# A change to a kernel

A Trainium2 kernel in raw Bass for eight cores. Each change is traced through the code before it is run; then its result is given, and at the end why.

## The inputs

The reference program's inputs, by name, type and shape, before any split over the cores:

~~~text
L0_attn_x: float32 [4, 2048, 2048]
L0_attn_Wq: float32 [2048, 2048]
L0_attn_bq: float32 [2048]
L0_attn_Wk: float32 [2048, 2048]
L0_attn_bk: float32 [2048]
L0_attn_Wv: float32 [2048, 2048]
L0_attn_bv: float32 [2048]
L0_attn_Wp: float32 [2048, 2048]
L0_attn_bp: float32 [2048]
L0_ffn_shared_w1: float32 [2, 2048, 1408]
L0_ffn_shared_b1: float32 [2, 1408]
L0_ffn_shared_w2: float32 [2, 1408, 2048]
L0_ffn_shared_b2: float32 [2, 2048]
L0_ffn_routed_w1: float32 [16, 2048, 1408]
L0_ffn_routed_b1: float32 [16, 1408]
L0_ffn_routed_w2: float32 [16, 1408, 2048]
L0_ffn_routed_b2: float32 [16, 2048]
L0_ffn_centroids: float32 [16, 2048]
L0_ffn_bias: float32 [16]
~~~

## The kernel

This version passes the check below. Parts that the changes do not touch are left out, as marked.

~~~python
import contextlib
import math
import numpy as np
import ml_dtypes
import concourse.bass as bass
import concourse.mybir as mybir
from concourse.bass_utils import run_bass_kernel_spmd
from concourse.alu_op_type import AluOpType
F32 = mybir.dt.float32
I32 = mybir.dt.int32
U32 = mybir.dt.uint32
IOFF = bass.IndirectOffsetOnAxis
BF16 = mybir.dt.bfloat16
AF = mybir.ActivationFunctionType
AX = mybir.AxisListType.X
ALU = AluOpType
BF = ml_dtypes.bfloat16
B, S, DM, H, HD = 4, 2048, 2048, 16, 128
NCH = DM // 128
LCH = 16
OWN = 8
SCALE = 1.0 / math.sqrt(2048.0)
EPS = 1e-5
DFF = 1408
FCH = DFF // 128
NRT = 16
NEG = -1.0e30
PIECE = 2048
NPC = 2 * FCH
NBLK = 3 * NRT
NSLOT = NBLK * 128
SKIP = 65536.0
F_TILES = [(0, 256), (256, 512), (512, 768), (768, 1024), (1024, 1280), (1280, 1408)]
NW1 = len(F_TILES)
TILES = (0, 7, 1, 6, 2, 5, 3, 4)
STEPS = H * OWN
ATT_PASSES = 93
def wplan():
    plan = []
    for h in range(H):
        plan.append((("wq", h), NCH * 128))
    for h in range(H):
        plan.append((("wk", h), NCH * 128))
    for s in range(4):
        plan.append((("wv", s), NCH * 512))
    for e in range(2):
        for ft, (f0, f1) in enumerate(F_TILES):
            plan.append((("w1", e, ft), NCH * (f1 - f0)))
    for dt in range(4):
        plan.append((("wp", dt), NCH * 512))
        plan.append((("w2", dt), 2 * FCH * 512))
    return plan
RC = {}
RC_N = 0
# ... lines 55 to 58 left out
def rconst():
    e = np.arange(16.0)
    rows = {"e16": e, "t8": 128.0 * np.arange(8), "x5": np.arange(5.0), "e3": 3 * e, "e384": 384 * e,
            "c80": (384 * e[:, None] + 384 + 128 * np.arange(5.0)[None, :]).reshape(-1),
            "j2": np.array([1.0, 2.0]), "f32": np.repeat(e, 2), "piece": 128.0 * np.arange(NPC)}
    out = np.zeros((128, RC_N), np.float32)
    for name, (a, b) in RC.items():
        out[:, a:b] = np.arange(128.0)[:, None] if name == "pcol" else rows[name][None, :]
    return out
WPLAN = wplan()
WOFFS = {}
# ... lines 70 to 73 left out
WTOTAL = _cur
def _lhsT_slab(W, c0, c1):
    K = W.shape[0] // 128
    return np.ascontiguousarray(
        W.reshape(K, 128, W.shape[1])[:, :, c0:c1].transpose(1, 0, 2).reshape(128, -1)
    )
# ... lines 80 to 104 left out
def pack_routed(inp):
    w1 = np.asarray(inp["L0_ffn_routed_w1"], np.float32)
    w2 = np.asarray(inp["L0_ffn_routed_w2"], np.float32)
    out = np.empty((NRT, NPC, 128, PIECE), np.float32)
    flat = w1.reshape(NRT, NCH, 128, DFF).transpose(0, 2, 1, 3).reshape(NRT, 128, FCH, PIECE)
    out[:, :FCH] = flat.transpose(0, 2, 1, 3)
    out[:, FCH:] = w2.reshape(NRT, FCH, 128, DM)
    return out.reshape(NRT * NPC * 128, PIECE)
def expert_passes():
    out = []
    for e in range(NRT):
        b = 3 * e
        out += [("L1", b, ()), ("L1", b + 1, (("HT", b), ("X", b + 2))), ("L1", b + 2, (("HT", b + 1),))]
        more = e + 1 < NRT
        out += [("L2", b, (("HT", b + 2),) + ((("X", b + 3),) if more else ()))]
        out += [("L2", b + 1, (("X", b + 4),) if more else ()), ("L2", b + 2, ())]
    return out
L1_COLS = ((0, 512), (512, 1024), (1024, 1408))
L1_LAST = tuple(-(-(i + 1) * PIECE // DFF) - 1 for i in range(FCH))
ROWS = {"L1": NCH, "L2": FCH}
QUARTERS = {"L1": (0, 4, 8, 12), "L2": (0, 3, 6, 9)}
MID_ROWS = {"L1": (6, 10), "L2": (4, 8)}
def shared_stage():
    att = []
    for s in range(STEPS + 2):
        att += [("S", s), ("T", s - 1), ("A", s - 2)]
    out = []
    for p, (what, b, mids) in enumerate(expert_passes()):
        for r in range(ROWS[what]):
            if r in QUARTERS[what]:
                q = 4 * p + QUARTERS[what].index(r)
                out += [op for k, op in enumerate(att) if k * 4 * ATT_PASSES // len(att) == q]
            if r in MID_ROWS[what] and MID_ROWS[what].index(r) < len(mids):
                out.append(mids[MID_ROWS[what].index(r)])
            out.append(("row", what, b, r))
        out.append(("end", what, b))
    return out
STAGE = shared_stage()
def tile_of(s):
    t = TILES[s % OWN]
    return s // OWN, t, t + 1
def score_groups(s):
    n = 256 * tile_of(s)[2]
    return [(c, min(c + 512, n)) for c in range(0, n, 512)]
def block_groups(s):
    n = 2 * tile_of(s)[2]
    return [(c, min(c + 8, n)) for c in range(0, n, 8)]
def step_ok(s):
    return 0 <= s < STEPS
def bank_table():
    held = [0] * 8
    table = {}
    def put(key, bank):
        held[bank] += 1
        table[key] = (bank, held[bank])
# ... lines 160 to 168 left out
    ring = (2, 3, 4, 7)
# ... lines 170 to 175 left out
    for h in range(H):
        for i in range(4):
            put(("K", h, i), i)
        if h == 1:
            put(("rank",), 5)
            put(("count",), 6)
    for s in range(4):
        for c in range(LCH):
            put(("V", s, c), 4 + c % 4)
    for n in range(2 * FCH):
        for t in range(2):
            put(("h", n, t), 2 * (n % 2) + t)
    for b in range(2):
        for i in range(2):
            put(("X", b, i), 5 + i)
    moe = small = 0
    for ev_ in STAGE:
        kind = ev_[0]
        keys = []
        if kind == "S" and step_ok(ev_[1]):
            keys = [("S", ev_[1], g) for g in range(len(score_groups(ev_[1])))]
        elif kind == "T" and step_ok(ev_[1]):
            keys = [("T", ev_[1], g) for g in range(len(block_groups(ev_[1])))]
        elif kind == "A" and step_ok(ev_[1]):
            keys = [("A", ev_[1])]
        elif kind in ("X", "HT"):
            keys = [ev_ + (i,) for i in range(2)]
        for key in keys:
            put(key, 5 + small % 3)
            small += 1
        if kind == "row" and ev_[3] == 0:
            for i in range(3 if ev_[1] == "L1" else 4):
                put(ev_[1:3] + (i,), moe % 5)
                moe += 1
# ... lines 210 to 215 left out
def build_nc():
    nc = bass.Bass("TRN2", target_bir_lowering=False)
    d_x = nc.dram_tensor("xin", [LCH, 128, DM], F32, kind="ExternalInput").ap()
    d_w = nc.dram_tensor("wstream", [WTOTAL], F32, kind="ExternalInput").ap()
    d_bqt = nc.dram_tensor("bqt", [128, H], F32, kind="ExternalInput").ap()
    d_bkt = nc.dram_tensor("bkt", [128, H], F32, kind="ExternalInput").ap()
    d_bvt = nc.dram_tensor("bvt", [128, H], F32, kind="ExternalInput").ap()
    d_b1t = nc.dram_tensor("b1t", [128, 2 * FCH], F32, kind="ExternalInput").ap()
    d_b1r = nc.dram_tensor("b1r", [NRT, DFF], F32, kind="ExternalInput").ap()
    d_wr = nc.dram_tensor("wrouted", [NRT * NPC * 128, PIECE], F32, kind="ExternalInput").ap()
    d_rc = nc.dram_tensor("rconst", [128, RC_N], F32, kind="ExternalInput").ap()
    d_cb = nc.dram_tensor("cbf", [128, 3, 128], BF16, kind="ExternalInput").ap()
    d_tok = nc.dram_tensor("tokid", [128, OWN], I32, kind="ExternalInput").ap()
    d_tabi = nc.dram_tensor("tabinit", [NSLOT, 8], I32, kind="ExternalInput").ap()
    d_bgr = nc.dram_tensor("bgrep", [128, NRT], F32, kind="ExternalInput").ap()
    d_b2s = nc.dram_tensor("b2s", [19, DM], F32, kind="ExternalInput").ap()
    d_cen = nc.dram_tensor("cen", [NRT, DM], F32, kind="ExternalInput").ap()
    d_idf = nc.dram_tensor("identf", [128, 128], F32, kind="ExternalInput").ap()
    d_mk = nc.dram_tensor("pairmask", [128, 256], BF16, kind="ExternalInput").ap()
    d_y = nc.dram_tensor("y", [1024, DM], F32, kind="ExternalOutput").ap()
    d_xn = nc.dram_tensor("xnrows", [1024, DM], BF16).ap()
    d_tab = nc.dram_tensor("slots", [NSLOT, 8], I32).ap()
    d_q = nc.dram_tensor("qheads", [H, 128, 1024], BF16).ap()
    d_k = nc.dram_tensor("kheads", [H, 128, 2048], BF16).ap()
    d_v = nc.dram_tensor("vheads", [H, 128, 2048], BF16).ap()
    d_o = nc.dram_tensor("oheads", [H, 128, 1024], BF16).ap()
    d_b3 = nc.dram_tensor("biasparts", [NRT * 3, DFF], BF16).ap()
    d_h = nc.dram_tensor("hidden", [2 * FCH, 128, 1024], BF16).ap()
    def wsrc(key):
        off, n = WOFFS[key]
        return d_w[off:off + 128 * n].rearrange("(p x) -> p x", p=128)
    probe = nc.alloc_sbuf_tensor("base_probe", [128, 32], F32)
    BASE = nc.lookup_mloc(probe).addr + 32
    END = 229376 - 64
    cur = [BASE]
    def alloc(name, shape, dtype):
        off = cur[0]
        per = int(np.prod(shape[1:])) * mybir.dt.size(dtype)
        cur[0] = (off + per + 31) & ~31
        assert cur[0] <= END, (name, cur[0] - END)
        return nc.alloc_sbuf_tensor_at(name, shape, dtype, offset=off)
    def area(offset, size):
        cur[0] = S0 + offset
        return S0 + offset + size
# ... lines 260 to 282 left out
    xnf_own = alloc("xnf_own", [128, NCH, 1024], BF16)
# ... lines 284 to 292 left out
    SG = alloc("SG", [128, OWN, NRT], F32)
    M8 = alloc("M8", [128, OWN, 8], F32)
    IX = alloc("IX", [128, OWN, 8], U32)
# ... lines 296 to 304 left out
    DD = alloc("DD", [128, NRT, 5], F32)
# ... lines 306 to 316 left out
    kst = [alloc("kst%d" % i, [128, 8, 2, 128], BF16) for i in range(2)]
    area(77824, 65536)
    wvs = [alloc("wvs%d" % i, [128, NCH, 512], BF16) for i in range(2)]
    vst = [alloc("vst%d" % i, [128, 4, LCH, 128], BF16) for i in range(2)]
    area(147456, 14080)
    b1f = alloc("b1f", [NRT, DFF], F32)
    b1p = [alloc("b1p%d" % i, [NRT, DFF], BF16) for i in range(3)]
    area(182272, 20480)
    w1r = [alloc("w1r%d" % i, [128, NCH, 256], BF16) for i in range(2)]
    hst = [alloc("hst%d" % i, [128, 1024], BF16) for i in range(2)]
    area(32768, 90112)
    wreg = [alloc("wreg%d" % r, [128, FCH * PIECE], BF16) for r in range(2)]
    xg = [alloc("xg%d" % i, [128, DM], BF16) for i in range(2)]
# ... lines 330 to 334 left out
    vb = [alloc("vb%d" % i, [128, LCH, 128], BF16) for i in range(2)]
    hpre = alloc("hpre", [128, DFF], BF16)
    assert cur[0] <= S0 + 182272, cur[0] - S0
    end = area(0, 32768)
    yb = [alloc("yb%d" % i, [128, DM], F32) for i in range(2)]
    scob, prob, atT = [None, None], [None, None], [None, None]
    scob[1] = alloc("scob1", [128, 2048], F32)
    prob[1] = alloc("prob1", [128, 2048], BF16)
    atT[1] = alloc("atT1", [128, 16, 128], BF16)
    assert cur[0] == end
    area(182272, 21000)
    scob[0] = alloc("scob0", [128, 1024], F32)
    prob[0] = alloc("prob0", [128, 1024], BF16)
    atT[0] = alloc("atT0", [128, 8, 128], BF16)
    ost = [alloc("ost%d" % i, [128, 1024], BF16) for i in range(2)]
    hT = [alloc("hT%d" % i, [128, FCH, 128], BF16) for i in range(3)]
    area(0, 16384)
    ys = [alloc("ys%d" % j, [128, 512], F32) for j in range(OWN)]
    oTb = alloc("oTb", [128, 6, 1024], BF16)
    G2 = alloc("G2", [32, 1024], F32)
    hb = alloc("hb", [128, 2 * FCH, 1024], BF16)
    wps, w2s = [None, None], [None, None]
    wps[1] = alloc("wps1", [128, NCH, 512], BF16)
    w2s[0] = alloc("w2s0", [128, 2 * FCH, 512], BF16)
# ... lines 359 to 361 left out
    end = area(153344, 20480)
# ... lines 363 to 367 left out
    ps = [stack.enter_context(nc.psum_tensor("psF%d" % i, [128, 512], F32)) for i in range(8)]
    def sem(name):
        return stack.enter_context(nc.semaphore(name))
    def sems(name, n):
        return [sem("%s%d" % (name, i)) for i in range(n)]
# ... lines 373 to 378 left out
    s_rank, s_rt, s_pay = sem("masks"), sem("route"), sem("payload")
    s_tabi, s_tab, s_tabs, s_widx = sem("tabinit"), sem("tab"), sem("tabs"), sem("widx")
    s_wr, s_qst, s_kst = sems("wring", 4), sems("qst", 2), sems("kst", 2)
    s_wv, s_vst, s_w1, s_hst = sems("wv", 2), sems("vst", 2), sems("w1_", 2), sems("hst", 2)
    s_qb, s_kb, s_vb, s_ost = sems("qb", 2), sems("kb", 2), sems("vb", 2), sems("ost", 2)
# ... lines 384 to 387 left out
    s_b1f, s_b1p, s_b3 = sem("b1f"), sem("b1parts"), sem("b3")
    s_out = sem("yadd")
# ... lines 390 to 392 left out
    G = bank_table()
    N_ROUTE = 87
    N_CONST = 10
    def xtile(blk):
        return (xnf_own if blk % 2 == 0 else xnf_sib), (blk // 2) * 128
    def prog_tensor(pe):
        def wait_bank(key):
            b, n = G[key]
            if n > 1:
                pe.wait_ge(ev[b], n - 1)
            return ps[b], mm[b]
        def wait_moved(key):
            b, n = G[key]
            pe.wait_ge(ev[b], n)
        def turn(key, src, c0, c1):
            p, done = wait_bank(key)
            pb = p[:].bitcast(BF16)
            for c in range(c0, c1):
                m = pe.transpose(pb[:, (c - c0) * 128:(c - c0 + 1) * 128], src[:, c * 128:(c + 1) * 128],
                                 cb[:, 2, :])
            m.then_inc(done, 1)
# ... lines 414 to 433 left out
        for dc in range(NCH):
# ... lines 435 to 490 left out
                    m = pe.matmul(p[:], xt[:, dc, xo:xo + 128], wvs[s % 2][:, dc, :],
                                  start=(dc == 0), stop=(dc == NCH - 1))
                m.then_inc(done, 1)
        for e in range(2):
            for ft, (f0, f1_) in enumerate(F_TILES):
                w = e * NW1 + ft
                pe.wait_ge(s_w1[w % 2], 16 * (w // 2 + 1))
                for f in range(f0 // 128, f1_ // 128):
                    n, o = e * FCH + f, f * 128 - f0
                    p0, done0 = wait_bank(("h", n, 0))
                    p1, done1 = wait_bank(("h", n, 1))
                    for dc in range(NCH):
                        m0 = pe.matmul(p0[:], w1r[w % 2][:, dc, o:o + 128], xnf_own[:, dc, 0:512],
                                       start=(dc == 0), stop=(dc == NCH - 1))
                        m1 = pe.matmul(p1[:], w1r[w % 2][:, dc, o:o + 128], xnf_own[:, dc, 512:1024],
                                       start=(dc == 0), stop=(dc == NCH - 1))
                    m0.then_inc(done0, 1)
                    m1.then_inc(done1, 1)
        def turn_x(b):
            pe.wait_ge(s_xg[b % 2], 16 * (b // 2 + 1))
            for i in range(2):
                turn(("X", b, i), xg[b % 2], 8 * i, 8 * i + 8)
        def turn_h(b):
            for i in range(3):
                wait_moved(("L1", b, i))
            for i in range(2):
                turn(("HT", b, i), hpre, 8 * i, min(8 * i + 8, FCH))
        def scores(s):
            h, t, pairs = tile_of(s)
            if s % OWN == 0:
                pe.wait_ge(s_qb[h % 2], 16 * (h // 2 + 1))
                pe.wait_ge(s_kb[h % 2], 16 * (h // 2 + 1))
            groups = score_groups(s)
            for g, (c0, c1) in enumerate(groups):
                last = g == len(groups) - 1
                p, done = wait_bank(("S", s, g))
                m = pe.matmul(p[:, 0:c1 - c0], qb[h % 2][:, t * 128:(t + 1) * 128], kb[h % 2][:, c0:c1],
                              start=True, stop=not last)
                if last:
                    m = pe.matmul(p[:, c1 - c0 - 256:c1 - c0], cb[:, 2, :], mk[:], start=False, stop=True)
                m.then_inc(done, 1)
        def turn_p(s):
            pe.wait_ge(s_prob, s + 1)
            for g, (c0, c1) in enumerate(block_groups(s)):
                turn(("T", s, g), prob[s % 2], c0, c1)
        def values(s):
            h, t, pairs = tile_of(s)
            if s % OWN == 0:
                pe.wait_ge(s_vb[h % 2], 16 * (h // 2 + 1))
            for g in range(len(block_groups(s))):
                wait_moved(("T", s, g))
            p, done = wait_bank(("A", s))
            for c in range(2 * pairs):
                m = pe.matmul(p[:, 0:128], vb[h % 2][:, c, :], atT[s % 2][:, c, :],
                              start=(c == 0), stop=(c == 2 * pairs - 1))
            m.then_inc(done, 1)
        def wait_piece(layer, b, i):
            pe.wait_ge(s_pw[layer][i], 16 * (3 * (b // 3) + b % 3 + 1))
        def row_1(b, dc):
            if dc == 0:
# ... lines 551 to 554 left out
                else:
                    pe.wait_ge(s_b1[b % 4], 16 * len([a for a in range(b % 4, b + 1, 4) if a % 3]))
            for i in range(FCH):
                if dc * DFF <= i * PIECE < (dc + 1) * DFF or (dc == 0 and i == 0):
# ... lines 559 to 592 left out
        for at in STAGE:
            kind = at[0]
            if kind == "row":
                (row_1 if at[1] == "L1" else row_2)(at[2], at[3])
            elif kind == "X":
                turn_x(at[1])
            elif kind == "HT":
                turn_h(at[1])
            elif kind == "S" and step_ok(at[1]):
                scores(at[1])
            elif kind == "T" and step_ok(at[1]):
                turn_p(at[1])
            elif kind == "A" and step_ok(at[1]):
                values(at[1])
        for i in range(2):
# ... lines 608 to 634 left out
    def prog_scalar(act):
        def wait_full(key):
            b, n = G[key]
            act.wait_ge(mm[b], n)
            return ps[b], ev[b]
        def wait_ended(key):
            b, n = G[key]
            act.wait_ge(mm[b], n)
        def move_hi(k):
            p, done = wait_full(("hi", k, 0))
            xt, col = (xnf_own if k < OWN else xnf_sib), (k % OWN) * 128
            act.activation(xt[:, 0:8, col:col + 128], p[:].bitcast(BF16).rearrange("p (c t) -> p c t", c=8),
                           AF.Copy).then_inc(done, 1)
        def move_q(h):
            if h >= 2:
                act.wait_ge(s_qst[h % 2], 16 * (h // 2))
            for g in range(2):
                p, done = wait_full(("Q", h, g))
                act.activation(qst[h % 2][:, g * 512:(g + 1) * 512], p[:], AF.Identity,
                               bias=bqt[:, h:h + 1]).then_inc(done, 1)
# ... lines 655 to 698 left out
        for h in range(H):
            if h >= 2:
                act.wait_ge(s_kst[h % 2], 16 * (h // 2))
            for i in range(4):
                p, done = wait_full(("K", h, i))
                g = 4 * (i % 2)
                act.activation(kst[h % 2][:, g:g + 4, i // 2, :], p[:].rearrange("p (j x) -> p j x", j=4),
                               AF.Identity, bias=bkt[:, h:h + 1]).then_inc(done, 1)
        for i in range(2):
            act.wait_ge(s_qst[i], 16 * (H // 2))
        for n in range(2 * FCH):
            if n >= 2:
                act.wait_ge(s_hst[n % 2], 16 * (n // 2))
            for t in range(2):
                p, done = wait_full(("h", n, t))
                act.activation(hst[n % 2][:, t * 512:(t + 1) * 512], p[:], AF.Relu,
                               bias=b1t[:, n:n + 1]).then_inc(done, 1)
        def move_x(b):
            p, done = wait_full(("X", b, 0))
            act.activation(xT[b % 2][:, 0:8, :].rearrange("p c t -> p (c t)"), p[:].bitcast(BF16),
                           AF.Copy).then_inc(done, 1)
        def move_h(b):
            p, done = wait_full(("HT", b, 0))
            act.activation(hT[b % 3][:, 0:8, :].rearrange("p c t -> p (c t)"), p[:].bitcast(BF16),
                           AF.Relu).then_inc(done, 1)
        def move_scores(s):
            if s >= 2:
                act.wait_ge(s_exp, s - 1)
            for g, (c0, c1) in enumerate(score_groups(s)):
                p, done = wait_full(("S", s, g))
                act.activation(scob[s % 2][:, c0:c1], p[:, 0:c1 - c0], AF.Identity,
                               scale=SCALE).then_inc(done, 1)
        def exponentials(s):
            n = 256 * tile_of(s)[2]
            act.wait_ge(s_max, s + 1)
            if s >= 2:
                for g in range(len(block_groups(s - 2))):
                    wait_ended(("T", s - 2, g))
            act.activation(prob[s % 2][:, 0:n], scob[s % 2][:, 0:n], AF.Exp, bias=amx[:, s % 4, 0:1],
                           scale=1.0, accum_out=amx[:, s % 4, 1:2]).then_inc(s_exp, 1)
        def move_p(s):
            for g, (c0, c1) in enumerate(block_groups(s)):
                if g == 1:
                    if s >= 2:
                        wait_ended(("A", s - 2))
                    p, done = wait_full(("T", s, g))
                    act.activation(atT[s % 2][:, c0:c1, :].rearrange("p c t -> p (c t)"),
                                   p[:].bitcast(BF16)[:, 0:(c1 - c0) * 128], AF.Copy).then_inc(done, 1)
        def move_o(s):
            h, t, pairs = tile_of(s)
            if h >= 2 and s % OWN == 0:
                act.wait_ge(s_ost[h % 2], 16 * (h // 2))
            p, done = wait_full(("A", s))
            act.activation(ost[h % 2][:, t * 128:(t + 1) * 128], p[:, 0:128], AF.Identity,
                           bias=bvt[:, h:h + 1]).then_inc(done, 1)
        def move_y(b):
            if b >= 2:
                act.wait_ge(s_out, 16 * (b - 1))
            for i in (0, 2):
                p, done = wait_full(("L2", b, i))
                act.activation(yb[b % 2][:, i * 512:(i + 1) * 512], p[:], AF.Copy,
                               scale=tabs[:, b, 1:2].bitcast(F32)).then_inc(done, 1)
        move_x(0)
        move_x(1)
        for i in range(2):
            act.wait_ge(s_hst[i], 16 * FCH)
        act.wait_ge(s_tabs, 16)
        for at in STAGE:
            kind = at[0]
            if kind == "X":
                move_x(at[1])
            elif kind == "HT":
                move_h(at[1])
            elif kind == "S" and step_ok(at[1]):
                move_scores(at[1])
            elif kind == "T" and step_ok(at[1]):
                move_p(at[1])
            elif kind == "A":
                if step_ok(at[1]):
                    move_o(at[1])
# ... lines 779 to 782 left out
    def route(dve):
        done = [0]
        def then(step):
            done[0] += 1
            step.then_inc(s_rt, 1)
            dve.wait_ge(s_rt, done[0])
        def const(name):
            return rc[:, RC[name][0]:RC[name][1]]
        def flat(t, n):
            return t[:, 0:n]
        def row(i):
            return rv[:, i, :]
        def over(ap, a, b):
            return ap.unsqueeze(2).to_broadcast([128, a, b])
        def times(ap, a, b):
            return ap.unsqueeze(1).to_broadcast([128, a, b])
# ... lines 799 to 845 left out
        P = DD[:].rearrange("p e x -> p (e x)")
# ... lines 847 to 898 left out
    def prog_vector(dve):
        def wait_full(key):
            b, n = G[key]
            dve.wait_ge(mm[b], n)
            return ps[b], ev[b]
        def wait_ended(key):
            b, n = G[key]
            dve.wait_ge(mm[b], n)
        def move_hi(k):
            p, done = wait_full(("hi", k, 1))
            xt, col = (xnf_own if k < OWN else xnf_sib), (k % OWN) * 128
            dve.tensor_copy(xt[:, 8:16, col:col + 128],
                            p[:].bitcast(BF16).rearrange("p (c t) -> p c t", c=8)).then_inc(done, 1)
        def move_lo(j):
            if j >= 2:
                wait_ended(("g", j - 2))
            for i in range(2):
                p, done = wait_full(("lo", j, i))
                dve.tensor_copy(lofm[j % 2][:, 8 * i:8 * i + 8, :].rearrange("p c t -> p (c t)"),
                                p[:].bitcast(BF16)).then_inc(done, 1)
        dve.memset(pay[:], 0).then_inc(s_pay, 1)
        dve.wait_ge(s_const, N_CONST * 16)
        for k in range(LCH):
# ... lines 922 to 931 left out
            dve.wait_ge(s_mv, k + 1)
            dve.tensor_scalar(vt[:, sb, 0:1], mv[:, sb, 1:2], EPS, None, ALU.add).then_inc(s_var, 1)
            dve.wait_ge(s_rstd, k + 1)
            if k < OWN:
                dve.tensor_scalar(stab[:, j, 0:1], vt[:, sb, 2:3], 1.0, None, ALU.add).then_inc(s_shift, 1)
                dve.scalar_tensor_tensor(stab[:, j, 1:2], mv[:, sb, 0:1], -1.0, vt[:, sb, 2:3],
                                         ALU.mult, ALU.mult).then_inc(s_shift, 1)
# ... lines 939 to 966 left out
        for j in range(OWN):
            dve.max(out=M8[:, j, :], in_=SG[:, j, :]).then_inc(s_gate, 1)
        for j in range(OWN):
            dve.wait_ge(s_gate, 2 + j)
# ... lines 971 to 983 left out
        for s in range(4):
            if s >= 2:
                dve.wait_ge(s_vst[s % 2], 16)
            for c in range(LCH):
                p, done = wait_full(("V", s, c))
                dve.tensor_copy(vst[s % 2][:, :, c, :], p[:].rearrange("p (h x) -> p h x", h=4)).then_inc(done, 1)
        for i in range(2):
            dve.wait_ge(s_vst[i], 16 * 2)
        for i in range(2):
            dve.memset(xg[i][:], 0.0).then_inc(s_widx, 1)
# ... lines 994 to 996 left out
        def move_x(b):
            p, done = wait_full(("X", b, 1))
            dve.tensor_copy(xT[b % 2][:, 8:16, :].rearrange("p c t -> p (c t)"),
                            p[:].bitcast(BF16)).then_inc(done, 1)
        def move_h(b):
            n = FCH - 8
            p, done = wait_full(("HT", b, 1))
            dve.tensor_scalar(hT[b % 3][:, 8:FCH, :].rearrange("p c t -> p (c t)"),
                              p[:].bitcast(BF16)[:, 0:n * 128], 0.0, None, ALU.max).then_inc(done, 1)
        def maxima(s):
            for g in range(len(score_groups(s))):
                b, n = G["S", s, g]
                dve.wait_ge(ev[b], n)
            dve.reduce_max(amx[:, s % 4, 0:1], scob[s % 2][:, 0:256 * tile_of(s)[2]], axis=AX,
                           negate=True).then_inc(s_max, 1)
        def divide(s):
            n = 256 * tile_of(s)[2]
            dve.wait_ge(s_exp, s + 1)
            dve.reciprocal(amx[:, s % 4, 2:3], amx[:, s % 4, 1:2]).then_inc(s_rsum, 1)
            dve.wait_ge(s_rsum, s + 1)
            dve.tensor_scalar(prob[s % 2][:, 0:n], prob[s % 2][:, 0:n], amx[:, s % 4, 2:3], None,
                              ALU.mult).then_inc(s_prob, 1)
        def move_p(s):
            c0, c1 = block_groups(s)[0]
            if s >= 2:
                wait_ended(("A", s - 2))
            p, done = wait_full(("T", s, 0))
            dve.tensor_copy(atT[s % 2][:, c0:c1, :].rearrange("p c t -> p (c t)"),
                            p[:].bitcast(BF16)[:, 0:(c1 - c0) * 128]).then_inc(done, 1)
        def move_1(b):
            if b > 0:
                wait_ended(("HT", b - 1, 1))
            for i, (c0, c1) in enumerate(L1_COLS):
                p, done = wait_full(("L1", b, i))
                dve.tensor_copy(hpre[:, c0:c1], p[:, 0:c1 - c0]).then_inc(done, 1)
        def move_y(b):
            if b >= 2:
                dve.wait_ge(s_out, 16 * (b - 1))
            for i in (1, 3):
                p, done = wait_full(("L2", b, i))
                dve.tensor_scalar(yb[b % 2][:, i * 512:(i + 1) * 512], p[:],
                                  tabs[:, b, 1:2].bitcast(F32), None, ALU.mult).then_inc(done, 1)
        move_x(0)
        move_x(1)
        wait_ended(("h", 2 * FCH - 1, 1))
        for i in range(2):
            dve.wait_ge(s_hst[i], 16 * FCH)
        dve.wait_ge(s_tabs, 16)
        for at in STAGE:
            kind = at[0]
            if kind == "X":
                move_x(at[1])
            elif kind == "HT":
                move_h(at[1])
            elif kind == "S" and step_ok(at[1] - 1):
# ... lines 1052 to 1070 left out
    def prog_gpsimd(pool):
        def wait_done(key):
            b, n = G[key]
            pool.wait_ge(mm[b], n)
        def load_ring(i):
            key = ("wq", i) if i < H else ("wk", i - H)
            pool.dma_start(out=wring[i % 4][:].rearrange("p c x -> p (c x)"),
                           in_=wsrc(key)).then_inc(s_wr[i % 4], 16)
        def load_v(s):
            pool.dma_start(out=wvs[s % 2][:].rearrange("p c x -> p (c x)"),
                           in_=wsrc(("wv", s))).then_inc(s_wv[s % 2], 16)
        def load_1(w):
            f0, f1_ = F_TILES[w % NW1]
            pool.dma_start(out=w1r[w % 2][:, :, 0:f1_ - f0],
                           in_=wsrc(("w1", w // NW1, w % NW1)).rearrange("p (c x) -> p c x", c=NCH)
                           ).then_inc(s_w1[w % 2], 16)
        def load_piece(u, i):
            row = ((u // 2) * NPC + (u % 2) * FCH + i) * 128
            pool.dma_start(out=wreg[u % 2][:, i * PIECE:(i + 1) * PIECE],
                           in_=d_wr[row:row + 128, :]).then_inc(s_pw[u % 2][i], 16)
        for i in range(2 * H):
            if i >= 4:
# ... lines 1093 to 1099 left out
        load_v(1)
        pool.wait_ge(s_rt, N_ROUTE)
        pool.wait_ge(s_tabi, 16)
        for a in range(OWN * 4):
            pool.indirect_dma_start(out=d_tab, out_offset=IOFF(ap=sidx[:, a:a + 1], axis=0),
                                    in_=pay[:, a, :], in_offset=None).then_inc(s_tab, 16)
        wait_done(("K", H - 1, 3))
        load_1(0)
        load_1(1)
        for s in (2, 3):
            wait_done(("V", s - 2, LCH - 1))
            load_v(s)
        wait_done(("V", 3, LCH - 1))
        for i in range(2):
            pool.wait_ge(s_kst[i], 16 * (H // 2))
            pool.wait_ge(s_vst[i], 16 * 2)
        for w in range(2, 2 * NW1):
            e, ft = (w - 2) // NW1, (w - 2) % NW1
            wait_done(("h", e * FCH + F_TILES[ft][1] // 128 - 1, 1))
            load_1(w)
            for x in (2 * w - 4, 2 * w - 3):
                load_piece(x // FCH, x % FCH)
        for x in (20, 21):
            load_piece(x // FCH, x % FCH)
        last_token = pool.to_reg(1023)
        last_row = pool.to_reg(NRT * NPC * 128 - 1)
        def gather_x(b):
            if b >= 2:
                wait_done(("X", b - 2, 1))
            pool.indirect_dma_start(out=xg[b % 2][:], out_offset=None, in_=d_xn,
                                    in_offset=IOFF(ap=tabs[:, b, 0:1], axis=0),
                                    bounds_check=last_token, oob_is_err=False).then_inc(s_xg[b % 2], 16)
        def gather_b1(b):
            if b >= 4:
                wait_done(("L1", b - 4, 2))
            f = 2 * (b // 3) + b % 3 - 1
            pool.indirect_dma_start(out=b3s[b % 4][:], out_offset=None, in_=d_b3,
                                    in_offset=IOFF(ap=b1idx[0:3, f:f + 1], axis=0)
                                    ).then_inc(s_b1[b % 4], 16)
        def add_y(b):
            for i in range(4):
                bank, n = G["L2", b, i]
                pool.wait_ge(ev[bank], n)
            if b > 0:
                pool.wait_ge(s_out, 16 * b)
            pool.indirect_dma_start(out=d_y, out_offset=IOFF(ap=tabs[:, b, 0:1], axis=0), in_=yb[b % 2][:],
                                    in_offset=None, bounds_check=last_token, oob_is_err=False,
                                    compute_op=ALU.add).then_inc(s_out, 16)
        pool.wait_ge(s_b3, 16 * 3)
        pool.wait_ge(s_widx, 3)
        pool.wait_ge(s_tabs, 16)
        for i in range(2):
# ... lines 1152 to 1154 left out
        gather_x(1)
        gather_b1(1)
        gather_b1(2)
        gather_x(2)
        gather_x(3)
        passed = None
        for what, b, mids in expert_passes():
            layer, j = (0 if what == "L1" else 1), b % 3
            u = 2 * (b // 3) + layer
            for i in range(FCH):
                if i < FCH - 1:
                    pool.wait_ge(s_used[layer], (FCH - 1) * b + i + 1)
                else:
                    wait_done((what, b, 2 if layer == 0 else 3))
                if j < 2:
                    f = 2 * (b // 3) + j
                    piece = layer * FCH + i
                    pool.indirect_dma_start(out=wreg[layer][:, i * PIECE:(i + 1) * PIECE], out_offset=None,
                                            in_=d_wr, in_offset=IOFF(ap=widx[:, f, piece:piece + 1], axis=0),
                                            bounds_check=last_row,
                                            oob_is_err=False).then_inc(s_pw[layer][i], 16)
                if j < 2 and 1 <= u < 2 * NRT - 1 and i % 2 == 1 and i < 2 * (4 if j == 0 else 3):
                    load_piece(u + 1, 4 + 4 * j + i // 2)
                if j == 2 and u + 2 < 2 * NRT and i < 4:
                    load_piece(u + 2, i)
                if i == 3 and passed is not None:
                    add_y(passed)
                    passed = None
                if i == 5 and what == "L2" and j == 0 and b + 3 < NBLK:
                    gather_b1(b + 4)
                    gather_b1(b + 5)
# ... lines 1186 to 1192 left out
        def load_wp(dt):
            pool.dma_start(out=wps[dt % 2][:].rearrange("p c x -> p (c x)"),
                           in_=wsrc(("wp", dt))).then_inc(s_wp[dt % 2], 16)
        def load_w2(dt):
            pool.dma_start(out=w2s[dt % 2][:].rearrange("p c x -> p (c x)"),
                           in_=wsrc(("w2", dt))).then_inc(s_w2[dt % 2], 16)
# ... lines 1199 to 1201 left out
        for i in range(4):
            bank, n = G["L2", NBLK - 1, i]
            pool.wait_ge(ev[bank], n)
        for i in range(2):
            pool.wait_ge(s_ost[i], 16 * (H // 2))
        load_w2(1)
        for dt in (2, 3):
            pool.wait_ge(s_wdone, dt - 1)
# ... lines 1210 to 1212 left out
    def prog_sync(sp):
        def wait_moved(key):
            b, n = G[key]
            sp.wait_ge(ev[b], n)
        def wait_done(key):
            b, n = G[key]
            sp.wait_ge(mm[b], n)
        def load_x(k):
            sp.dma_start(out=xstage[k % 4][:], in_=d_x[k]).then_inc(s_x[k % 4], 16)
        def store_q(h):
            for g in range(2):
                wait_moved(("Q", h, g))
            sp.dma_start(out=d_q[h], in_=qst[h % 2][:]).then_inc(s_qst[h % 2], 16)
        load_x(0)
        load_x(1)
# ... lines 1228 to 1230 left out
        sp.dma_start(out=cstage[:], in_=d_cen).then_inc(s_cen, 16)
        load_x(2)
        load_x(3)
        sp.dma_start(out=d_tab, in_=d_tabi).then_inc(s_tabi, 16)
# ... lines 1235 to 1249 left out
        sp.dma_start(out=b1f[:], in_=d_b1r).then_inc(s_b1f, 16)
        for h in range(6, H):
            store_q(h)
        for h in range(H):
            for i in range(4):
                wait_moved(("K", h, i))
            sp.dma_start(out=d_k[h], in_=kst[h % 2][:].rearrange("p j o x -> p (j o x)")
                         ).then_inc(s_kst[h % 2], 16)
        sp.wait_ge(s_b1p, 5)
        for i in range(3):
            sp.dma_start(out=d_b3.rearrange("(e i) f -> i e f", i=3)[i], in_=b1p[i][:]).then_inc(s_b3, 16)
        for s in range(4):
            for c in range(LCH - 4, LCH):
                wait_moved(("V", s, c))
            sp.dma_start(out=d_v[4 * s:4 * s + 4].rearrange("h p x -> p h x"),
                         in_=vst[s % 2][:].rearrange("p h c x -> p h (c x)")).then_inc(s_vst[s % 2], 16)
        sp.wait_ge(s_tab, 16 * OWN * 4)
        sp.dma_start(out=tabs[:], in_=d_tab.rearrange("(b p) c -> p b c", p=128)[:, :, 0:2]).then_inc(s_tabs, 16)
        def load_b1(b):
            sp.dma_start(out=b3s[b % 4][:], in_=d_b3[b:b + 3, :]).then_inc(s_b1own, 16)
        def load_head(h):
            sp.dma_start(out=qb[h % 2][:], in_=d_q[h]).then_inc(s_qb[h % 2], 16)
            sp.dma_start(out=kb[h % 2][:], in_=d_k[h]).then_inc(s_kb[h % 2], 16)
            sp.dma_start(out=vb[h % 2][:].rearrange("p c x -> p (c x)"), in_=d_v[h]).then_inc(s_vb[h % 2], 16)
        for i in range(2):
            sp.wait_ge(s_qst[i], 16 * (H // 2))
            sp.wait_ge(s_kst[i], 16 * (H // 2))
            sp.wait_ge(s_vst[i], 16 * 2)
        sp.wait_ge(s_rt, N_ROUTE)
        sp.wait_ge(s_b3, 16 * 3)
        load_b1(0)
        load_head(0)
        load_head(1)
        for n in range(2 * FCH):
            for t in range(2):
                wait_moved(("h", n, t))
            sp.dma_start(out=d_h[n], in_=hst[n % 2][:]).then_inc(s_hst[n % 2], 16)
        for at in STAGE:
            kind = at[0]
            if kind == "A" and step_ok(at[1]) and at[1] % OWN == OWN - 1:
                h = at[1] // OWN
                for s in range(at[1] - OWN + 1, at[1] + 1):
                    wait_moved(("A", s))
                sp.dma_start(out=d_o[h], in_=ost[h % 2][:]).then_inc(s_ost[h % 2], 16)
                if h + 2 < H:
                    load_head(h + 2)
            elif kind == "end" and at[1] == "L1":
# ... lines 1297 to 1301 left out
                elif b == NBLK - 1:
                    for i in range(3):
                        wait_moved(("L1", b, i))
                    for i in range(2):
                        sp.wait_ge(s_hst[i], 16 * FCH)
                    sp.dma_start(out=hb[:], in_=d_h.rearrange("n p x -> p n x")).then_inc(s_hb, 16)
                    sp.dma_start(out=b2s[:], in_=d_b2s).then_inc(s_b2s, 16)
        for i in range(2):
            sp.wait_ge(s_ost[i], 16 * (H // 2))
        sp.dma_start(out=oTa[:], in_=d_o[0:10].rearrange("h p x -> p h x")).then_inc(s_oT, 16)
        sp.dma_start(out=oTb[:], in_=d_o[10:H].rearrange("h p x -> p h x")).then_inc(s_oT, 16)
        sp.wait_ge(s_out, 16 * NBLK)
        def load_y(dt, j):
            sp.dma_start(out=ys[j][:], in_=d_y[j * 128:(j + 1) * 128, dt * 512:(dt + 1) * 512]
                         ).then_inc(s_ys[j], 16)
# ... lines 1317 to 1339 left out
def own_rows(core):
    return np.concatenate([np.arange(128) + 128 * (2 * t + core % 2) for t in range(OWN)])
# ... lines 1342 to 1378 left out
def kernel(**inputs):
    nc = build_nc()
    in_maps = make_inputs(inputs)
    res = run_bass_kernel_spmd(nc, in_maps, core_ids=list(range(8)))
    out = np.empty((B, S, DM), np.float32)
    for c in range(8):
        out[c // 2, own_rows(c), :] = res.results[c]["y"][:1024]
    return out
~~~

## The check

Each version is built for the chip and then run in the instruction-level simulator with its race detector on. The run must end, and the outputs must be finite and agree with the reference within bounds. A version can fail by a data race, a semaphore race, a deadlock, NaN or inf, wrong values, a read of memory that it has not written, or a refusal by the build. The simulator fills memory that was never written with NaN and refuses most reads of bytes that still belong to an earlier tile.

## Change 1, to the kernel above

~~~diff
--- before.py
+++ after.py
@@ -34,6 +34,7 @@
 NW1 = len(F_TILES)
 TILES = (0, 7, 1, 6, 2, 5, 3, 4)
 STEPS = H * OWN
+HID_FIRST, HID_PASSES = 4, 20
 ATT_PASSES = 93
 def wplan():
     plan = []
@@ -133,13 +134,25 @@
         for r in range(ROWS[what]):
             if r in QUARTERS[what]:
                 q = 4 * p + QUARTERS[what].index(r)
-                out += [op for k, op in enumerate(att) if k * 4 * ATT_PASSES // len(att) == q]
+                out += [("H", n) for n in range(2 * FCH)
+                        if max(0, n - HID_FIRST + 1) * 4 * HID_PASSES // (2 * FCH - HID_FIRST + 1) == q]
+                out += [op for k, op in enumerate(att)
+                        if 4 * HID_PASSES + k * 4 * (ATT_PASSES - HID_PASSES) // len(att) == q]
             if r in MID_ROWS[what] and MID_ROWS[what].index(r) < len(mids):
                 out.append(mids[MID_ROWS[what].index(r)])
             out.append(("row", what, b, r))
         out.append(("end", what, b))
     return out
 STAGE = shared_stage()
+def hidden_done():
+    out, n = {}, 0
+    for at in STAGE:
+        if at[0] == "H":
+            n += 1
+        elif at[0] == "row" and at[3] == 0:
+            out[at[1:3]] = n
+    return out
+HID_DONE = hidden_done()
 def tile_of(s):
     t = TILES[s % OWN]
     return s // OWN, t, t + 1
@@ -182,9 +195,6 @@
     for s in range(4):
         for c in range(LCH):
             put(("V", s, c), 4 + c % 4)
-    for n in range(2 * FCH):
-        for t in range(2):
-            put(("h", n, t), 2 * (n % 2) + t)
     for b in range(2):
         for i in range(2):
             put(("X", b, i), 5 + i)
@@ -198,6 +208,8 @@
             keys = [("T", ev_[1], g) for g in range(len(block_groups(ev_[1])))]
         elif kind == "A" and step_ok(ev_[1]):
             keys = [("A", ev_[1])]
+        elif kind == "H":
+            keys = [("h", ev_[1], t) for t in range(2)]
         elif kind in ("X", "HT"):
             keys = [ev_ + (i,) for i in range(2)]
         for key in keys:
@@ -321,7 +333,7 @@
     area(147456, 14080)
     b1f = alloc("b1f", [NRT, DFF], F32)
     b1p = [alloc("b1p%d" % i, [NRT, DFF], BF16) for i in range(3)]
-    area(182272, 20480)
+    area(153344, 20480)
     w1r = [alloc("w1r%d" % i, [128, NCH, 256], BF16) for i in range(2)]
     hst = [alloc("hst%d" % i, [128, 1024], BF16) for i in range(2)]
     area(32768, 90112)
@@ -335,19 +347,15 @@
     vb = [alloc("vb%d" % i, [128, LCH, 128], BF16) for i in range(2)]
     hpre = alloc("hpre", [128, DFF], BF16)
     assert cur[0] <= S0 + 182272, cur[0] - S0
-    end = area(0, 32768)
+    area(176640, 27000)
     yb = [alloc("yb%d" % i, [128, DM], F32) for i in range(2)]
-    scob, prob, atT = [None, None], [None, None], [None, None]
-    scob[1] = alloc("scob1", [128, 2048], F32)
-    prob[1] = alloc("prob1", [128, 2048], BF16)
-    atT[1] = alloc("atT1", [128, 16, 128], BF16)
+    hT = [alloc("hT%d" % i, [128, FCH, 128], BF16) for i in range(3)]
+    end = area(0, 28672)
+    scob = [alloc("scob%d" % i, [128, 1024 * (i + 1)], F32) for i in range(2)]
+    prob = [alloc("prob%d" % i, [128, 1024 * (i + 1)], BF16) for i in range(2)]
+    atT = [alloc("atT%d" % i, [128, 8 * (i + 1), 128], BF16) for i in range(2)]
+    ost = [alloc("ost%d" % i, [128, 1024], BF16) for i in range(2)]
     assert cur[0] == end
-    area(182272, 21000)
-    scob[0] = alloc("scob0", [128, 1024], F32)
-    prob[0] = alloc("prob0", [128, 1024], BF16)
-    atT[0] = alloc("atT0", [128, 8, 128], BF16)
-    ost = [alloc("ost%d" % i, [128, 1024], BF16) for i in range(2)]
-    hT = [alloc("hT%d" % i, [128, FCH, 128], BF16) for i in range(3)]
     area(0, 16384)
     ys = [alloc("ys%d" % j, [128, 512], F32) for j in range(OWN)]
     oTb = alloc("oTb", [128, 6, 1024], BF16)
@@ -491,21 +499,20 @@
                     m = pe.matmul(p[:], xt[:, dc, xo:xo + 128], wvs[s % 2][:, dc, :],
                                   start=(dc == 0), stop=(dc == NCH - 1))
                 m.then_inc(done, 1)
-        for e in range(2):
-            for ft, (f0, f1_) in enumerate(F_TILES):
-                w = e * NW1 + ft
-                pe.wait_ge(s_w1[w % 2], 16 * (w // 2 + 1))
-                for f in range(f0 // 128, f1_ // 128):
-                    n, o = e * FCH + f, f * 128 - f0
-                    p0, done0 = wait_bank(("h", n, 0))
-                    p1, done1 = wait_bank(("h", n, 1))
-                    for dc in range(NCH):
-                        m0 = pe.matmul(p0[:], w1r[w % 2][:, dc, o:o + 128], xnf_own[:, dc, 0:512],
-                                       start=(dc == 0), stop=(dc == NCH - 1))
-                        m1 = pe.matmul(p1[:], w1r[w % 2][:, dc, o:o + 128], xnf_own[:, dc, 512:1024],
-                                       start=(dc == 0), stop=(dc == NCH - 1))
-                    m0.then_inc(done0, 1)
-                    m1.then_inc(done1, 1)
+        def hidden(n):
+            e, f = n // FCH, n % FCH
+            ft = [i for i, (f0, f1_) in enumerate(F_TILES) if f0 <= 128 * f < f1_][0]
+            w, o = e * NW1 + ft, 128 * f - F_TILES[ft][0]
+            pe.wait_ge(s_w1[w % 2], 16 * (w // 2 + 1))
+            p0, done0 = wait_bank(("h", n, 0))
+            p1, done1 = wait_bank(("h", n, 1))
+            for dc in range(NCH):
+                m0 = pe.matmul(p0[:], w1r[w % 2][:, dc, o:o + 128], xnf_own[:, dc, 0:512],
+                               start=(dc == 0), stop=(dc == NCH - 1))
+                m1 = pe.matmul(p1[:], w1r[w % 2][:, dc, o:o + 128], xnf_own[:, dc, 512:1024],
+                               start=(dc == 0), stop=(dc == NCH - 1))
+            m0.then_inc(done0, 1)
+            m1.then_inc(done1, 1)
         def turn_x(b):
             pe.wait_ge(s_xg[b % 2], 16 * (b // 2 + 1))
             for i in range(2):
@@ -598,6 +605,8 @@
                 turn_x(at[1])
             elif kind == "HT":
                 turn_h(at[1])
+            elif kind == "H":
+                hidden(at[1])
             elif kind == "S" and step_ok(at[1]):
                 scores(at[1])
             elif kind == "T" and step_ok(at[1]):
@@ -704,9 +713,7 @@
                 g = 4 * (i % 2)
                 act.activation(kst[h % 2][:, g:g + 4, i // 2, :], p[:].rearrange("p (j x) -> p j x", j=4),
                                AF.Identity, bias=bkt[:, h:h + 1]).then_inc(done, 1)
-        for i in range(2):
-            act.wait_ge(s_qst[i], 16 * (H // 2))
-        for n in range(2 * FCH):
+        def move_hidden(n):
             if n >= 2:
                 act.wait_ge(s_hst[n % 2], 16 * (n // 2))
             for t in range(2):
@@ -761,12 +768,16 @@
         move_x(0)
         move_x(1)
         for i in range(2):
-            act.wait_ge(s_hst[i], 16 * FCH)
+            act.wait_ge(s_qst[i], 16 * (H // 2))
+        act.wait_ge(s_rt, N_ROUTE)
+        act.wait_ge(s_b3, 16 * 3)
         act.wait_ge(s_tabs, 16)
         for at in STAGE:
             kind = at[0]
             if kind == "X":
                 move_x(at[1])
+            elif kind == "H":
+                move_hidden(at[1])
             elif kind == "HT":
                 move_h(at[1])
             elif kind == "S" and step_ok(at[1]):
@@ -1038,9 +1049,8 @@
                                   tabs[:, b, 1:2].bitcast(F32), None, ALU.mult).then_inc(done, 1)
         move_x(0)
         move_x(1)
-        wait_ended(("h", 2 * FCH - 1, 1))
-        for i in range(2):
-            dve.wait_ge(s_hst[i], 16 * FCH)
+        for i in range(2):
+            dve.wait_ge(s_qst[i], 16 * (H // 2))
         dve.wait_ge(s_tabs, 16)
         for at in STAGE:
             kind = at[0]
@@ -1103,24 +1113,16 @@
         for a in range(OWN * 4):
             pool.indirect_dma_start(out=d_tab, out_offset=IOFF(ap=sidx[:, a:a + 1], axis=0),
                                     in_=pay[:, a, :], in_offset=None).then_inc(s_tab, 16)
-        wait_done(("K", H - 1, 3))
-        load_1(0)
-        load_1(1)
         for s in (2, 3):
             wait_done(("V", s - 2, LCH - 1))
             load_v(s)
+        pool.wait_ge(s_b3, 16 * 3)
+        load_1(0)
+        load_1(1)
         wait_done(("V", 3, LCH - 1))
         for i in range(2):
             pool.wait_ge(s_kst[i], 16 * (H // 2))
             pool.wait_ge(s_vst[i], 16 * 2)
-        for w in range(2, 2 * NW1):
-            e, ft = (w - 2) // NW1, (w - 2) % NW1
-            wait_done(("h", e * FCH + F_TILES[ft][1] // 128 - 1, 1))
-            load_1(w)
-            for x in (2 * w - 4, 2 * w - 3):
-                load_piece(x // FCH, x % FCH)
-        for x in (20, 21):
-            load_piece(x // FCH, x % FCH)
         last_token = pool.to_reg(1023)
         last_row = pool.to_reg(NRT * NPC * 128 - 1)
         def gather_x(b):
@@ -1145,7 +1147,6 @@
             pool.indirect_dma_start(out=d_y, out_offset=IOFF(ap=tabs[:, b, 0:1], axis=0), in_=yb[b % 2][:],
                                     in_offset=None, bounds_check=last_token, oob_is_err=False,
                                     compute_op=ALU.add).then_inc(s_out, 16)
-        pool.wait_ge(s_b3, 16 * 3)
         pool.wait_ge(s_widx, 3)
         pool.wait_ge(s_tabs, 16)
         for i in range(2):
@@ -1155,9 +1156,13 @@
         gather_x(1)
         gather_b1(1)
         gather_b1(2)
+        for u in range(2):
+            for i in range(FCH):
+                load_piece(u, i)
         gather_x(2)
         gather_x(3)
         passed = None
+        loaded = 2
         for what, b, mids in expert_passes():
             layer, j = (0 if what == "L1" else 1), b % 3
             u = 2 * (b // 3) + layer
@@ -1177,6 +1182,12 @@
                     load_piece(u + 1, 4 + 4 * j + i // 2)
                 if j == 2 and u + 2 < 2 * NRT and i < 4:
                     load_piece(u + 2, i)
+                if i in (2, 8) and loaded < 2 * NW1 and F_TILES[(loaded - 2) % NW1][1] // 128 - 1 + FCH * (
+                        (loaded - 2) // NW1) < HID_DONE[what, b]:
+                    e, ft = (loaded - 2) // NW1, (loaded - 2) % NW1
+                    wait_done(("h", e * FCH + F_TILES[ft][1] // 128 - 1, 1))
+                    load_1(loaded)
+                    loaded += 1
                 if i == 3 and passed is not None:
                     add_y(passed)
                     passed = None
@@ -1202,8 +1213,7 @@
         for i in range(4):
             bank, n = G["L2", NBLK - 1, i]
             pool.wait_ge(ev[bank], n)
-        for i in range(2):
-            pool.wait_ge(s_ost[i], 16 * (H // 2))
+        pool.wait_ge(s_out, 16 * NBLK)
         load_w2(1)
         for dt in (2, 3):
             pool.wait_ge(s_wdone, dt - 1)
@@ -1272,21 +1282,23 @@
             sp.dma_start(out=kb[h % 2][:], in_=d_k[h]).then_inc(s_kb[h % 2], 16)
             sp.dma_start(out=vb[h % 2][:].rearrange("p c x -> p (c x)"), in_=d_v[h]).then_inc(s_vb[h % 2], 16)
         for i in range(2):
-            sp.wait_ge(s_qst[i], 16 * (H // 2))
-            sp.wait_ge(s_kst[i], 16 * (H // 2))
             sp.wait_ge(s_vst[i], 16 * 2)
-        sp.wait_ge(s_rt, N_ROUTE)
-        sp.wait_ge(s_b3, 16 * 3)
         load_b1(0)
-        load_head(0)
-        load_head(1)
-        for n in range(2 * FCH):
-            for t in range(2):
-                wait_moved(("h", n, t))
-            sp.dma_start(out=d_h[n], in_=hst[n % 2][:]).then_inc(s_hst[n % 2], 16)
         for at in STAGE:
             kind = at[0]
-            if kind == "A" and step_ok(at[1]) and at[1] % OWN == OWN - 1:
+            if kind == "H":
+                n = at[1]
+                for t in range(2):
+                    wait_moved(("h", n, t))
+                sp.dma_start(out=d_h[n], in_=hst[n % 2][:]).then_inc(s_hst[n % 2], 16)
+                if n == 2 * FCH - 1:
+                    for i in range(2):
+                        sp.wait_ge(s_qst[i], 16 * (H // 2))
+                        sp.wait_ge(s_kst[i], 16 * (H // 2))
+                        sp.wait_ge(s_hst[i], 16 * FCH)
+                    load_head(0)
+                    load_head(1)
+            elif kind == "A" and step_ok(at[1]) and at[1] % OWN == OWN - 1:
                 h = at[1] // OWN
                 for s in range(at[1] - OWN + 1, at[1] + 1):
                     wait_moved(("A", s))
~~~

### Trace

1. The hunks, in order.
- `HID_FIRST, HID_PASSES = 4, 20`; `shared_stage` emits 22 `("H", n)` operations and starts attention at quarter 80. `HID_DONE` counts the H operations before row 0 of each pass.
- `bank_table`: the `h` keys move from banks 0..3 to the ring `5 + small % 3`.
- SBUF: `w1r`/`hst` move to 153344; `yb`/`hT` to 176640; `scob`, `prob`, `atT`, `ost` to 0..28672.
- Tensor: `hidden(n)` runs from the stage.
- Scalar: `move_hidden(n)`; the `s_hst` waits go, and waits on `s_qst`, `s_rt`, `s_b3` come before the stage.
- Vector: the wait for the last `h` and the `s_hst` waits go; `s_qst` waits come.
- Pool: `load_1(0)` and `load_1(1)` come after `s_b3`; `load_piece` for u = 0, 1 is up front; later `load_1` calls sit inside the passes; `s_ost` becomes `s_out` before `load_w2(1)`.
- Sync: `s_qst`, `s_kst`, `s_rt`, `s_b3` go from before `load_b1(0)`; `load_head(0)` and `load_head(1)` follow H 21.
Partly left out: bank_table, prog_gpsimd, prog_scalar, prog_sync, route, row_1, and some allocations.

2. Schedule by hand. n = 0..3 gives q = 0. n = 4: 80//19 = 4 (pass 1). n = 8: 400//19 = 21 (pass 5, second quarter). n = 10: 29 (pass 7). n = 11: 33 (pass 8). n = 13: 42 (pass 10). n = 21: 1440//19 = 75 (pass 18). Attention begins at q = 80, pass 20, and its last k stays under 80 + 292 = 372 of 384 quarters. All H operations precede all S operations.

3. Can the tensor engine wait for a weight tile that pool only loads after a later row? `HID_DONE` for passes 0..8 is 4, 5, 6, 7, 8, 8, 9, 10, 11. Load 2 needs n = 1 below 4: pass 0, i = 2. Load 3 needs n = 3 below 4: pass 0, i = 8. Tile 2 is wanted by n = 4 in pass 1. Load 4 needs n = 5: pass 2, wanted by n = 8 in pass 5. Load 5 (n = 7): pass 4, wanted in pass 7. Load 7 (n = 10): pass 8, wanted in pass 10. The tail: load 11 (n = 18) falls in pass 16, wanted by n = 21 in pass 18. Each load comes in a pass before its use, and `wait_done(("h", ...))` names an H already issued before that pass's row 0. No cycle here.

4. Is `s_w1` ambiguous? Load w + 2 into `w1r[w % 2]` follows the done count of the last `h` reading tile w, and that matmul had waited `16 * (w // 2 + 1)`. One load per slot is in flight.

5. Banks. `keys = [("h", ev_[1], t) for t in range(2)]` takes ring entries in stage order; tensor and scalar both walk `STAGE`. `wait_bank` waits `ev[b]` at n − 1, which the move of the bank's previous key supplies: scalar's `move_hidden` where that key is an `h`. Two consecutive ring entries are different banks of 5, 6, 7, so p0 and p1 are distinct, and a 512-column fp32 output is one bank.

6. `hst` back-pressure: `act.wait_ge(s_hst[n % 2], 16 * (n // 2))` is met by sync, which stores `hst` at each H in stage order after `wait_moved`. n = 2 needs 16, from n = 0. Sync's other stage items sit at their own stage positions. This closes.

7. Overlays. `w1r` is 16384 bytes and `hst` 4096, so 153344..173824. `qb` + `kb` + `vb` is 4096 + 8192 + 8192 = 20480, the same size; their exact offset depends on unseen lines. Head loads follow `wait_moved(("h", 21, t))` and `sp.wait_ge(s_hst[i], 16 * FCH)`, so both `w1r` readers and `hst` readers are finished. `b1f`/`b1p` occupy 147456..161536 and overlap `w1r`; pool's `wait_ge(s_b3, 48)` precedes `load_1(0)`. That one is guarded.

8. Low area: `scob` 12288, `prob` 6144, `atT` 6144, `ost` 4096: 28672, so the assert holds. First writes there come after scalar has waited on `h` 21. `oTb` lies at 16384..28672 and loads after both `s_ost` waits. `yb` + `hT` is 16384 + 8448, ending at 201472, below the old 203008.

9. `load_w2(1)` now waits `s_out` at `16 * NBLK`. Whether the last `add_y` was issued earlier lies in omitted lines after the pass loop; the printed lines do not decide it.

10. Removed sync waits. `load_b1(0)` is `sp.dma_start(out=b3s[b % 4][:], in_=d_b3[b:b + 3, :])`: it reads DRAM rows 0..2 of `d_b3`. The writers are the three transfers `sp.dma_start(out=d_b3.rearrange(...)[i], in_=b1p[i][:]).then_inc(s_b3, 16)`, and i = 0, 1, 2 write rows 0, 1, 2 for e = 0. Before the change `sp.wait_ge(s_b3, 16 * 3)` stood between. Does any remaining wait imply it?
- Sync's V waits need vector's `ev`, then tensor's `mm`, then `load_v(3)`. Pool's `pool.wait_ge(s_b3, 16 * 3)` comes after `load_v(3)`, so this chain does not carry it.
- `s_tab` at 512 comes from the scatters, before that pool wait as well.
- `s_vst` at 32 counts the V stores, not the bias stores.
- Scalar's new `s_b3` wait comes after `move_x(1)`, and nothing sync waited on lies behind it.
Only issue order on the same queue remains. The Trainium skill's DMA page states that a later transfer can read stale data behind an earlier one, even on the same engine and queue, and that the completion semaphore is the ordering. So the read of `d_b3` is unordered with its three writes.

11. Could long elapsed time be the ordering? V work on the tensor engine separates the two in practice, so the values are probably right, but elapsed time is no happens-before edge. Whether the detector grants order to transfers on one queue is not stated; the kernel elsewhere waits before re-reading its own stores, as with `s_qst` before `load_head` and `s_hst` before `hb`.

12. The other removed sync waits: `s_qst` and `s_kst` reappear before `load_head`; the `s_rt` wait moves to scalar and is already on pool. `load_b1(0)` writes `b3s[0]`, whose address is unseen, so nothing is rested on a possible overlap.

13. Weighing. The schedule, the weight ring, the banks and the visible overlays close. The one open place is `load_b1(0)` against the `d_b3` stores, missing its edge on every schedule and met before the expert passes. The forecast is a data race in DRAM; the remaining doubt is a detector that takes same-queue transfers as ordered.

Verdict before the run: it fails with a data race (chance of passing: 30 in 100).

### Result

The version passed the check. It also gave the right result on a Trainium2 chip.

## Why change 1 passed

A near version failed with a data race:

~~~text
RaceCondition: Single-core race (core 0)
WRITE(b3s0_127) without proper synchronization with prior op READ(vst1_112) that updates vst1 to 32, but this WRITE only waited on vst1 >= 16. Both are SDMA packets (numbered per (queue, engine) ring, over the whole run, in the order their producers registered them): prior is packets on HWDGE queue of SP (qSPDynamicHW) engines 0,1,2,3,4,5,6,7,8,9,10,11,12,13,14,15 (#83 on engine 0); current is packets on HWDGE queue of SP (qSPDynamicHW) engines 0,1,2 (#85 on engine 0): the two DMAs spray these bytes over their engines differently (or the simulator does not know which engine moves which byte of [cut]
[cut]
~~~

From that version to this one:

~~~diff
--- before.py
+++ after.py
@@ -1282,4 +1282,6 @@
             sp.dma_start(out=kb[h % 2][:], in_=d_k[h]).then_inc(s_kb[h % 2], 16)
             sp.dma_start(out=vb[h % 2][:].rearrange("p c x -> p (c x)"), in_=d_v[h]).then_inc(s_vb[h % 2], 16)
+        for i in range(2):
+            sp.wait_ge(s_vst[i], 16 * 2)
         load_b1(0)
         for at in STAGE:
@@ -1294,5 +1296,4 @@
                         sp.wait_ge(s_qst[i], 16 * (H // 2))
                         sp.wait_ge(s_kst[i], 16 * (H // 2))
-                        sp.wait_ge(s_vst[i], 16 * 2)
                         sp.wait_ge(s_hst[i], 16 * FCH)
                     load_head(0)
~~~

The most exposed place was `load_b1(0)`, whose `s_b3` wait the change removes from sync. Two retained waits, `sp.wait_ge(s_vst[i], 16 * 2)`, protect both its read and its write.

The read: all four V stores are issued on SP after the three `d_b3` stores. The message puts a V store on engines 0 to 15. The Trainium skill's DMA page says a semaphore increment is a strongly ordered write that lands only after every earlier write from that engine. The full `s_vst` count therefore shows that the bias rows have landed, whichever engines carried them. That the detector credits this edge is likely; no message states it.

The write: `b3s0` lies on bytes of `vst1`. The near version moved the `s_vst` waits to the last H, after `load_b1(0)`. Sync was then covered only to 16, likely through vector's `dve.wait_ge(s_vst[s % 2], 16)` and the V moves. The second store from `vst1` could still be reading, and the message names exactly that pair: "only waited on vst1 >= 16". Waiting for 32 before `load_b1(0)` closes it.

The trace in hindsight. Step 10 went wrong: "`s_vst` at 32 counts the V stores, not the bias stores", and "Only issue order on the same queue remains". It took a semaphore to vouch only for its own transfer. Its first bullet, "so this chain does not carry it", is false for the same reason: sync's V waits for s = 2 and 3 lie behind vector's `dve.wait_ge(s_vst[s % 2], 16)`, a full count of V stores issued after the `d_b3` stores. The loop `for s in range(4)` stands after the `d_b3` stores on the same SP queue, and its transfers cover 128 partitions, hence 16 engines; with the strongly ordered increment that was the missing edge. The page's warning that two transfers are not ordered was applied to a case where a later full completion count had been awaited. Step 11 then turned to elapsed time instead of that rule.

Step 12 set `b3s[0]` aside because its address is unseen, and so never weighed the risk that the retained `s_vst` loop covers. Step 13's "missing its edge on every schedule" falls with step 10. The counts in steps 2, 3 and 8 recount correctly.

To carry over. When a wait on an HWDGE store is removed, check whether a later store from the same queue, spread over all 16 engines, is awaited to its full count before the dependent read. Check separately that the read's SBUF destination is free of earlier transfers.
